# A change to a kernel

A Trainium2 kernel in raw Bass. Each change is traced through the code before it is run; then its result is given, and at the end why.

## The inputs

From the reference program:

~~~python
kernel_name = 'mk_sandwich_d1_jaxref_r8_128839'
_drawn_inputs = setup_inputs
def setup_inputs(seed: int=0):
    np.random.seed(seed)
    _w = jnp.asarray
    def _L0_attn_setup():
        import jax, jax.numpy as jnp
        import numpy as np
        INFTY_APPROX = 1e+30
        ROTARY_BASE = 10000.0
        ATTN_SCALE = 1.0 / 128.0
        def rope(x):
            T, D = (x.shape[-2], x.shape[-1])
            half = D // 2
            pos = jnp.arange(T, dtype=jnp.float32)[:, None]
            freqs = jnp.power(ROTARY_BASE, -jnp.arange(half, dtype=jnp.float32) / half)[None, :]
            rad = pos * freqs
            cos = jnp.cos(rad).astype(x.dtype)
            sin = jnp.sin(rad).astype(x.dtype)
            even, odd = jnp.split(x, 2, axis=-1)
            r_even = even * cos - odd * sin
            r_odd = even * sin + odd * cos
            return jnp.concatenate([r_even, r_odd], axis=-1)
        key = jax.random.key(seed)
        ks = jax.random.split(key, 5)
        B, T, M, H, D = (2, 256, 256, 16, 128)
        stddev = M ** (-0.5)
        return {'x': jax.random.normal(ks[0], (B, T, M), dtype=jnp.float32), 'wq': stddev * jax.random.normal(ks[1], (M, H, D), dtype=jnp.float32), 'wk': stddev * jax.random.normal(ks[2], (M, H, D), dtype=jnp.float32), 'wv': stddev * jax.random.normal(ks[3], (M, H, D), dtype=jnp.float32), 'wo': stddev * jax.random.normal(ks[4], (H, D, M), dtype=jnp.float32)}
    _L0_attn_in = _L0_attn_setup()
    def _L0_ffn_setup():
        import jax, jax.numpy as jnp
        import numpy as np
        ALPHA = 1.702
        LIMIT = 7.0
        TOP_K = 4
        B, S, H = (1, 128, 256)
        E, D = (16, 256)
        key = jax.random.key(seed)
        ks = jax.random.split(key, 7)
        s = 0.02
        return {'hidden_states': jax.random.normal(ks[0], (B, S, H), dtype=jnp.float32), 'router_weight': jax.random.normal(ks[1], (E, H), dtype=jnp.float32) * s, 'router_bias': jax.random.normal(ks[2], (E,), dtype=jnp.float32) * s, 'gate_up_proj': jax.random.normal(ks[3], (E, H, 2 * D), dtype=jnp.float32) * s, 'gate_up_proj_bias': jax.random.normal(ks[4], (E, 2 * D), dtype=jnp.float32) * s, 'down_proj': jax.random.normal(ks[5], (E, D, H), dtype=jnp.float32) * s, 'down_proj_bias': jax.random.normal(ks[6], (E, H), dtype=jnp.float32) * s}
    _L0_ffn_in = _L0_ffn_setup()
    _d = {'L0_attn_x': _L0_attn_in['x'], 'L0_attn_wq': _L0_attn_in['wq'], 'L0_attn_wk': _L0_attn_in['wk'], 'L0_attn_wv': _L0_attn_in['wv'], 'L0_attn_wo': _L0_attn_in['wo'], 'L0_ffn_router_weight': _L0_ffn_in['router_weight'], 'L0_ffn_router_bias': _L0_ffn_in['router_bias'], 'L0_ffn_gate_up_proj': _L0_ffn_in['gate_up_proj'], 'L0_ffn_gate_up_proj_bias': _L0_ffn_in['gate_up_proj_bias'], 'L0_ffn_down_proj': _L0_ffn_in['down_proj'], 'L0_ffn_down_proj_bias': _L0_ffn_in['down_proj_bias']}
    _x0 = _d['L0_attn_x']
    _d['L0_attn_x'] = jax.random.normal(jax.random.fold_in(jax.random.key(seed), 1), (4, 256, 256), dtype=_x0.dtype)
    del _x0
    return _d
def setup_inputs(seed=0):
    import zlib
    import numpy as np
    out = dict(_drawn_inputs(seed))
    spreads = {}
    factors = {}
    for name, (base, spread) in spreads.items():
        noise = np.random.default_rng([zlib.crc32(name.encode()), seed]).standard_normal(out[name].shape)
        drawn = base * np.exp(spread * noise) if base else spread * noise
        out[name] = jnp.asarray(drawn.astype(out[name].dtype))
    for name, factor in factors.items():
        out[name] = (out[name] * factor).astype(out[name].dtype)
    return out
~~~

## The kernel

This version passes the check below. Parts that the changes do not touch are left out, as marked.

~~~python
from contextlib import ExitStack
import numpy as np
import concourse.bass as bass
from concourse import mybir
F32 = mybir.dt.float32
F32R = mybir.dt.float32r
I32 = mybir.dt.int32
U32 = mybir.dt.uint32
ALU = mybir.AluOpType
ACT = mybir.ActivationFunctionType
AX_X = mybir.AxisListType.X
P = 128
B, T, M = 4, 256, 256
H, D = 16, 128
E, DF, TOP = 16, 256, 4
N = B * T
KM = M // P
TILES = N // P
SLOTS = B * H
LEAD = 4
# ... lines 21 to 26 left out
EARLY = ((N - T) * TOP - E * (P - 1) + P - 1) // P
# ... lines 28 to 35 left out
def block_kernel(nc, x_d, wq_d, wk_d, wv_d, wo_d, rw_d, rb_d, gu_d, gub_d, dn_d, dnb_d,
                 rope_cos_d, rope_sin_d, mask_d, ident_d, out_d):
    ctx = ExitStack()
    with ctx:
# ... lines 40 to 44 left out
        def part(name, shape, dt=F32):
            return scopes[-1].enter_context(nc.sbuf_tensor(name, shape, dt))
        x = sb("x", [P, TILES, M])
        xrow = sb("xrow", [P, TILES, ROW])
        xn = xrow[:, :, 0:M]
# ... lines 50 to 63 left out
        rwT = sb("rwT", [P, KM, E])
        rb = sb("rb", [P, E])
        blank = sb("blank", [P, ROW])
        before = sb("before", [P, P])
# ... lines 68 to 91 left out
        scopes.append(ExitStack())
        qk_h = part("qk_h", [P, H, 2, KM, D], F32R)
        qk_l = part("qk_l", [P, H, 2, KM, D], F32R)
        wv_h = part("wv_h", [P, H // 2, KM, 2 * D], F32R)
        wv_l = part("wv_l", [P, H // 2, KM, 2 * D], F32R)
        scopes.pop().close()
# ... lines 98 to 105 stand in the diff
        qkT = part("qkT", [P, QR, 2, T])
        score = part("score", [P, 2, P + T])
        row_bias = part("row_bias", [P, 2, 2])
        row_sum = part("row_sum", [P, 2, 2])
        row_rec = part("row_rec", [P, 2, 2])
# ... lines 111 to 116 stand in the diff
        wo_h = part("wo_h", [P, H, M], F32R)
        wo_l = part("wo_l", [P, H, M], F32R)
        scopes.append(ExitStack())
        raw_qk = [part(f"raw_qk{a}", [P, 2, KM, D]) for a in range(RAW)]
        raw_v = part("raw_v", [P, KM, 2 * D])
        raw_o = [part(f"raw_o{a}", [P, M]) for a in range(2)]
        scopes.pop().close()
        xT = part("xT", [P, KM, T])
# ... lines 125 to 139 left out
        xgT = sb("xgT", [P, XT, KM, P])
        gu_now = sb("gu_now", [P, 2, KM, 2, DF])
# ... lines 142 to 150 left out
        late_h = sb("late_h", [P, LATE, M], F32R)
        late_l = sb("late_l", [P, LATE, M], F32R)
        late_token = sb("late_token", [P, LATE, 2], I32)
        token = sb("token", [P, LATE])
        from_end = sb("from_end", [P, LATE, TILES])
        rows_d = nc.dram_tensor("rows_d", (BLANK + P, ROW), F32).ap()
# ... lines 157 to 163 stand in the diff
        ps_rank = [ps_spare[r + 1][:, 2 * E:4 * E] for r in range(B - 1)] + [bank[6][:, 0:2 * E]]
        ps_moeT = ps_spare[1:] + [bank[6]]
        ps_routeT = ps_spare[1:] + [bank[7]]
        ps_start = ps_spare[1:] + [bank[7]]
        ps_early_count = ps_spare[B - 1][:, 4 * E:5 * E]
        ps_early_table = ps_spare[B - 1]
        ps_count = bank[6][:, 2 * E:3 * E]
        ps_table = bank[6]
        ps_x = bank[0:2]
        ps_gu = bank[2:4]
        ps_y = bank[4:6]
        ps_out = [ps_y[i % 2] for i in range(TILE_MAX - 1)] + [ps_gu[TILE_MAX % 2]]
        ps_sum = bank[6:8] + bank[0:2]
# ... lines 177 to 204 left out
        pool_sin = sem("pool_sin")
# ... lines 206 to 217 left out
        act_pT = sem("act_pT")
        act_v = sem("act_v")
        act_oT = sem("act_oT")
# ... lines 221 to 234 left out
        dve_rope = sem("dve_rope")
        dve_max = sem("dve_max")
# ... lines 237 to 251 left out
        dve_table = sem("dve_table")
        dve_early_over = sem("dve_early_over")
        dve_early_plan = sem("dve_early_plan")
        dve_early_table = sem("dve_early_table")
# ... lines 256 to 263 left out
        pe_s = sem("pe_s")
        pe_pT = sem("pe_pT")
        pe_oT = sem("pe_oT")
        pe_v = sem("pe_v")
# ... lines 268 to 308 left out
        def entry(i, column):
            t, j = (early_table, i) if i < EARLY else (table, i - EARLY)
# ... lines 311 to 313 left out
        def _(sp):
# ... lines 315 to 335 left out
            def load_dn(e):
                sp.dma_start(dn_w[:, e, :, :], dn_rows[e]).then_inc(dma_dn, 16)
# ... lines 338 to 342 left out
            for h in range(RAW, H):
# ... lines 344 to 363 left out
            v_split(sp, H // 2 - 2)
            load_v(H // 2 - 1)
            for h in range(H - 4, H):
                sp.wait_ge(pool_o, h - 1)
                load_o(h)
            for j in range(H - 7, E * REGION // P // FILL_STEP):
# ... lines 370 to 376 left out
            for j in range(H // 2):
                sp.wait_ge(pe_qk, SLOTS - H + 2 * j + 2)
                load_gu(j)
                load_gu(E // 2 + j)
                if j == H // 2 - 1:
                    break
                sp.wait_ge(pe_v, (SLOTS - H) // 2 + j + 1)
                load_dn(j)
                load_dn(E // 2 + j)
            start_sum(2)
            def load_rows(i):
                row = sp.value_load(entry(i, 1), min_val=0, max_val=BLANK)
                if i >= XG:
                    sp.wait_ge(dma_sum[HOME[i - XG]], added(i - XG))
# ... lines 391 to 404 stand in the diff
            sp.wait_ge(dma_scatter, 16 * TILES * TOP)
            for i in range(EARLY, EARLY + 3):
                load_rows(i)
            start_sum(3)
            for i in range(EARLY + 3, EARLY + XG):
                load_rows(i)
# ... lines 411 to 413 left out
            for i in range(EARLY + XG, TILE_MAX):
                load_rows(i)
# ... lines 416 to 429 left out
        def _(pool):
# ... lines 431 to 448 left out
            def times_sine(n):
                pool.wait_ge(act_swap, n + 1)
                v = by_sin[:, n % 2, :].rearrange("p (b t) -> p b t", b=2)
                pool.tensor_tensor(v, v, rope_sin[:, :].unsqueeze(1).broadcast_to([P, 2, T]), ALU.mult).then_inc(pool_sin, 1)
# ... lines 453 to 459 left out
            def tables(part):
# ... lines 461 to 475 left out
                else:
                    pool.wait_ge(pool_table, 8)
                    pool.iota(xrow[:, :, TOKEN:TOKEN + 1].bitcast(I32), [[P, TILES], [0, 1]], base=0, channel_multiplier=1).then_inc(pool_table, 1)
                    pool.tensor_scalar(before[:, :], mask[:, P:T], 0.0, None, ALU.is_lt).then_inc(pool_table, 1)
                    pool.tensor_scalar(up_to[:, :, :], up_to[:, :, :], 0.0, None, ALU.is_ge).then_inc(pool_table, 1)
                    pool.memset(tile_edge[:, 0:1], -1.0).then_inc(pool_table, 1)
            power("x", 0)
# ... lines 483 to 490 stand in the diff
            low_qk(5)
            times_sine(3)
            low_o(0)
            pool.memset(blank[:, :], 0.0).then_inc(pool_blank, 1)
            pool.wait_ge(pool_blank, 1)
            pool.iota(blank[:, TOKEN:TOKEN + 1].bitcast(I32), [[0, 1]], base=N, channel_multiplier=1).then_inc(pool_blank, 1)
            for n in range(SLOTS):
                b, h = n // H, n % H
                if b == 0 and h >= 1 and h + 5 < H:
                    low_qk(h + 5)
                if n + LEAD < SLOTS:
                    times_sine(n + LEAD)
                if b == 0:
                    if h + 1 < H:
                        low_o(h + 1)
                    if h % 2 == 1 and h // 2 + 2 < H // 2:
# ... lines 507 to 554 left out
            for i in range(2, EARLY):
                add_rows(i)
            pool.wait_ge(dma_start, 16 * B)
            for i in range(EARLY, LAST):
# ... lines 559 to 562 left out
        def _(sc):
            def copy(out, in_):
                return sc.activation(out, in_, ACT.Copy)
            def high_qk(h):
                sc.wait_ge(dma_qk[h % RAW], 32 * (h // RAW) + 32)
                copy(qk_h[:, h, :, :, :], raw_qk[h % RAW][:, :, :, :]).then_inc(act_qk, 1)
            def high_v(g):
                sc.wait_ge(dma_v, 16 * g + 16)
                copy(wv_h[:, g, :, :], raw_v[:, :, :]).then_inc(act_wv, 1)
            def swap(n):
                sc.wait_ge(pe_qk, n + 1)
                if n >= 2:
                    sc.wait_ge(dve_rope, n - 1)
                copy(by_sin[0:64, n % 2, :], ps_qk[n % 2][64:128, :])
                copy(by_sin[64:128, n % 2, :], ps_qk[n % 2][0:64, :]).then_inc(act_swap, 1)
            def softmax_exp(n):
                sc.wait_ge(dve_max, n + 1)
                if n >= 2:
                    sc.wait_ge(pe_pT, n - 1)
                for i, (lo, hi) in enumerate([(0, P), (P, P + T)]):
                    e = sc.activation(prob[:, n % 2, lo:hi], score[:, n % 2, lo:hi], ACT.Exp,
                                      bias=row_bias[:, n % 2, i:i + 1], scale=-1.0,
                                      accum_out=row_sum[:, n % 2, i:i + 1])
                e.then_inc(act_exp, 1)
            def values(m):
                sc.wait_ge(pe_v, m + 1)
                if m >= 2:
                    sc.wait_ge(pe_oT, 2 * m - 2)
                copy(V[:, m % 2, :, :], ps_v[:, :].rearrange("p (s c) -> p s c", s=2)).then_inc(act_v, 1)
            def oT_high(n):
# ... lines 593 to 602 stand in the diff
                for i in range(2):
                    m = sc.activation(out[:, 2 * u + i, :], src[:, 2 * u + i, :], ACT.Identity,
                                      bias=shift[:, 2 * n + i:2 * n + i + 1], scale=rstd[:, 2 * n + i:2 * n + i + 1])
                    if each_tile is not None:
                        m.then_inc(each_tile, 1)
                if each_tile is None:
                    m.then_inc(act_norm, 1)
# ... lines 610 to 615 left out
            def xT_high(b):
                sc.wait_ge(pe_xT, b + 1)
                if b >= 2:
                    sc.wait_ge(pe_qk, H * (b - 1))
                    sc.wait_ge(pe_v, H // 2 * (b - 1))
                copy(xT_h[:, b % 2, :, :], ps_spare[b - 1][:, :].rearrange("p (k t) -> p k t", k=KM)).then_inc(act_xT, 1)
            def moeT_out(r):
                sc.wait_ge(pe_moeT, r + 1)
                if r:
                    sc.wait_ge(pe_logits, r)
                copy(xT[:, :, :], ps_moeT[r][:, :].rearrange("p (k t) -> p k t", k=KM)).then_inc(act_moeT, 1)
# ... lines 627 to 631 left out
            def routeT_out(r):
                sc.wait_ge(pe_routeT, r + 1)
                if r:
                    sc.wait_ge(pe_start, r)
                copy(routeT[:, :], ps_routeT[r][0:E, 0:2 * P]).then_inc(act_routeT, 1)
            def start_out(r):
# ... lines 638 to 640 left out
                copy(started[:, :, :], ps_start[r][:, :].rearrange("p (s m) -> p s m", s=2)).then_inc(act_start, 1)
            def load_table(function, c):
                sc.wait_ge(dma_ident, 16)
                sc.activation(idle[:, c:c + 1], ident[:, 0:1], function)
            def xgT_out(i):
                sc.wait_ge(pe_xgT, i + 1)
                if i >= XT:
                    sc.wait_ge(pe_gu, i - XT + 1)
                copy(xgT[:, i % XT, :, :], ps_x[i % 2][:, 0:KM * P].rearrange("p (k t) -> p k t", k=KM)).then_inc(act_xgT, 1)
            def gelu(i):
                sc.wait_ge(dve_gate, i + 1)
                if i >= 2:
                    sc.wait_ge(dve_act, i - 1)
                sc.activation(glu[:, i % 2, :, :], gate[:, i % 2, :, :], ACT.Gelu_apprx_sigmoid).then_inc(act_glu, 1)
            def place_gu(i):
                e = sc.value_load(entry(i, 0), min_val=0, max_val=E - 1)
                if i >= 2:
                    sc.wait_ge(pe_gu, i - 1)
                copy(gu_now[:, i % 2, 1, :, :], gu_w[:, bass.ds(e, 1), 1, :].rearrange("p o (d s) -> p (o s) d", s=2)).then_inc(act_gu, 1)
                return e
            def weigh(i, e):
                sc.wait_ge(pe_y, i + 1)
                if i >= LAST:
                    sc.activation(late_h[:, i - LAST, :], ps_out[i][:, 0:M], ACT.Copy,
                                  scale=xg[:, i % XG, bass.ds(e + M, 1)]).then_inc(act_y, 1)
                    return
                if i >= YR:
                    sc.wait_ge(dma_sum[HOME[i - YR]], added(i - YR))
                sc.activation(y[:, i % YR, :], ps_out[i][:, 0:M], ACT.Copy,
                              scale=xg[:, i % XG, bass.ds(e + M, 1)]).then_inc(act_y, 1)
            sc.dma_start(ident[:, :], ident_d).then_inc(dma_ident, 16)
# ... lines 672 to 682 stand in the diff
            high_qk(3)
            swap(1)
            values(0)
            high_v(1)
            swap(2)
            high_qk(4)
            swap(3)
# ... lines 690 to 696 stand in the diff
                if n + LEAD < SLOTS:
                    swap(n + LEAD)
                probT_out(n)
                if b == 0:
                    if h + 6 < H:
                        high_qk(h + 6)
                    if h % 2 == 0 and h // 2 + 2 < H // 2:
                        high_v(h // 2 + 2)
                    if h in (4, 5, 6):
                        normalise("x", h - 3, xn, x)
                if b < B - 1 and h == 9:
                    xT_high(b + 1)
                if b >= 1:
                    if h == 3:
                        normalise("b", b - 1, xn, x)
                    if h == 5:
                        if b == 1:
                            qk_split(sc, H - 1)
                            v_split(sc, H // 2 - 1)
                            sc.wait_ge(pool_o, H)
                        moeT_out(b - 1)
                    if h == 6:
                        expo_out(b - 1)
                    if h == (12 if b < B - 1 else 10):
                        routeT_out(b - 1)
                    if h == (13 if b < B - 1 else 11):
# ... lines 723 to 773 stand in the diff
                    xgT_out(i + 1)
                if i < TILE_MAX:
                    gelu(i)
                if i > EARLY:
                    weigh(i - 2, experts[i - 2])
                if EARLY + 4 <= i < EARLY + 8:
                    shift_x(i - EARLY - 4)
# ... lines 781 to 792 left out
        def _(dve):
# ... lines 794 to 812 left out
            def xT_low(b, ps):
                dve.wait_ge(act_xT, b + 1)
                dve.tensor_tensor(xT_l[:, b % 2, :, :], ps[:, :].rearrange("p (k t) -> p k t", k=KM),
                                  xT_h[:, b % 2, :, :].bitcast(F32), ALU.subtract).then_inc(dve_xT, 1)
            def cosine(n):
                dve.wait_ge(act_swap, n + 1)
                v = ps_qk[n % 2][:, :].rearrange("p (b t) -> p b t", b=2)
                dve.tensor_tensor(v, v, rope_cos[:, :].unsqueeze(1).broadcast_to([P, 2, T]), ALU.mult).then_inc(dve_cos, 1)
            def rotate(n):
                dve.wait_ge(pool_sin, n + 1)
                dve.wait_ge(dve_cos, n + 1)
                if n >= QR:
                    dve.wait_ge(pe_s, n - QR + 1)
                dve.tensor_tensor(qkT[:, n % QR, :, :].rearrange("p w t -> p (w t)"), ps_qk[n % 2][:, :], by_sin[:, n % 2, :],
                                  ALU.add).then_inc(dve_rope, 1)
            def row_max(n):
                dve.wait_ge(pe_s, n + 1)
                if n >= 2:
                    dve.wait_ge(act_exp, n - 1)
                dve.memset(row_sum[:, n % 2, :], 0.0)
                for i, (lo, hi) in enumerate([(0, P), (P, P + T)]):
                    m = dve.tensor_tensor_reduce(score[:, n % 2, lo:hi], ps_s[:, lo:hi], mask[:, P:T] if i == 0 else mask[:, :],
                                                 -1.0 / D, FILL, ALU.add, ALU.min, row_bias[:, n % 2, i:i + 1])
                m.then_inc(dve_max, 1)
            def normalise_prob(n):
                dve.wait_ge(act_exp, n + 1)
                dve.reciprocal(row_rec[:, n % 2, :], row_sum[:, n % 2, :]).then_inc(dve_rec, 1)
                dve.wait_ge(dve_rec, n + 1)
                for i, (lo, hi) in enumerate([(0, P), (P, P + T)]):
                    m = dve.tensor_scalar(prob[:, n % 2, lo:hi], prob[:, n % 2, lo:hi], row_rec[:, n % 2, i:i + 1],
                                          None, ALU.mult)
# ... lines 844 to 850 stand in the diff
                row_stats(ps_r[r % 2][:, :].rearrange("p (s m) -> p s m", s=2), "a", r, 0)
            def residual(r):
                n = NORMS.index(("a", r))
                dve.wait_ge(pool_rstd, n + 1)
                for i in range(2):
                    m = dve.scalar_tensor_tensor(out=x[:, 2 * r + i, :], in0=ps_r[r % 2][:, i * M:(i + 1) * M],
                                                 scalar=rstd[:, 2 * n + i:2 * n + i + 1], in1=x[:, 2 * r + i, :],
                                                 op0=ALU.mult, op1=ALU.add)
                m.then_inc(dve_taken, 1)
                dve.wait_ge(dve_taken, r + 1)
                row_stats(x, "b", r)
            def small_tables():
# ... lines 863 to 866 left out
                dve.tensor_copy(rwT[:, :, :], small[:, 4 * E:6 * E].rearrange("p (k e) -> p k e", k=KM)).then_inc(dve_small, 1)
# ... lines 868 to 929 left out
            def leave_out_early():
                chain(dve.tensor_scalar(before_end[:, :], before_end[:, :], float(EARLY), 0.0, ALU.add, ALU.max))
# ... lines 932 to 938 left out
            def early_table_out():
                dve.wait_ge(pe_early_table, 1)
                dve.tensor_copy(early_table[0:1, 0:2 * P], ps_early_table[0:1, 0:2 * P]).then_inc(dve_early_table, 1)
# ... lines 942 to 958 left out
            def table_out():
                dve.wait_ge(pe_table, 1)
                dve.tensor_copy(table[0:1, 0:2 * P], ps_table[0:1, 0:2 * P]).then_inc(dve_table, 1)
# ... lines 962 to 971 left out
            def place_gu(i):
                e = dve.value_load(entry(i, 0), min_val=0, max_val=E - 1)
                if i >= 2:
                    dve.wait_ge(pe_gu, i - 1)
                dve.tensor_copy(gu_now[:, i % 2, 0, :, :],
                                gu_w[:, bass.ds(e, 1), 0, :].rearrange("p o (d s) -> p (o s) d", s=2)).then_inc(dve_gu, 1)
                return e
            def clamp(i, e):
# ... lines 980 to 992 left out
            def gated(i):
                dve.wait_ge(act_glu, i + 1)
                dve.wait_ge(dve_up, i + 1)
                if i >= AR:
                    dve.wait_ge(pe_y, i - AR + 1)
                dve.scalar_tensor_tensor(out=act[:, i % AR, :, :], in0=up[:, i % 2, :, :], scalar=1.0 + LIMIT,
                                         in1=glu[:, i % 2, :, :], op0=ALU.min, op1=ALU.mult).then_inc(dve_act, 1)
            dve.memset(qkT[:, 0, :, :], 0.0).then_inc(dve_idle, 1)
            dve.wait_ge(dma_x[0], 16)
            row_stats(x, "x", 0)
            low_qk(0)
            xT_low(0, ps_s)
            low_qk(1)
# ... lines 1006 to 1015 stand in the diff
            rotate(2)
            cosine(3)
# ... lines 1018 to 1024 stand in the diff
                if n + 1 < SLOTS:
                    normalise_prob(n + 1)
                if b == 0:
                    if h + 1 < H:
                        high_o(h + 1)
# ... lines 1030 to 1034 left out
                if b >= 1:
                    if h == 1:
                        attn_stats(b - 1)
                    if h == 2:
                        residual(b - 1)
# ... lines 1040 to 1042 left out
                        share(b - 1)
                        place(b - 1)
                if b == B - 1:
                    if h == 8:
                        count_early()
                    if h == 9:
# ... lines 1049 to 1056 stand in the diff
                    row_max(n + 2)
# ... lines 1058 to 1084 stand in the diff
            plan_tiles()
            clamp(5, experts[5])
            gated(5)
            experts[7] = place_gu(7)
            table_out()
            clamp(6, experts[6])
            gated(6)
# ... lines 1092 to 1101 stand in the diff
                dve.wait_ge(dve_token, 1)
                dve.tensor_tensor(from_end[:, :, :], full_edge[:, :].unsqueeze(1).broadcast_to([P, LATE, TILES]),
                                  token[:, :].unsqueeze(2).broadcast_to([P, LATE, TILES]), ALU.subtract).then_inc(dve_token, 1)
                dve.wait_ge(dve_token, 2)
            def which_token(j, u):
                tiles = slice(2 * u, 2 * u + 2)
# ... lines 1108 to 1114 left out
            for i in range(EARLY, TILE_MAX):
                if i + 1 < TILE_MAX:
                    experts[i + 1] = place_gu(i + 1)
                clamp(i, experts[i])
                gated(i)
                if i == EARLY + 10:
                    token_rows()
                if EARLY + 10 < i <= EARLY + 10 + 4 * LATE:
                    which_token((i - EARLY - 11) // 4, (i - EARLY - 11) % 4)
                if i - 2 >= LAST:
                    late_low(i - 2 - LAST, experts[i - 2])
            for j in range(LATE - 2, LATE):
                late_low(j, experts[LAST + j])
# ... lines 1128 to 1150 left out
        def _(pe):
# ... lines 1152 to 1157 left out
            def qk_chunk(n):
                b, h = n // H, n % H
# ... lines 1160 to 1163 left out
                if n >= 2:
                    pe.wait_ge(dve_rope, n - 1)
                for w in range(2):
                    m = product(ps_qk[n % 2][:, w * T:(w + 1) * T],
                                [(qk_h[:, h, w, k, :], qk_l[:, h, w, k, :], xT_h[:, b % 2, k, :], xT_l[:, b % 2, k, :])
                                 for k in range(KM)])
                m.then_inc(pe_qk, 1)
            def v_half(m, s):
                b, g = m // (H // 2), m % (H // 2)
# ... lines 1173 to 1180 left out
                v = product(ps_v[:, s * T:(s + 1) * T], [(xT_h[:, b % 2, k, cols], xT_l[:, b % 2, k, cols], wv_h[:, g, k, :], wv_l[:, g, k, :])
                                                         for k in range(KM)])
                if s == 1:
                    v.then_inc(pe_v, 1)
            def scores(n):
                pe.wait_ge(dve_rope, n + 1)
                if n:
                    pe.wait_ge(dve_max, n)
                pe.matmul(ps_s[:, 0:P], qkT[:, n % QR, 0, 0:P], qkT[:, n % QR, 1, 0:P], start=True, stop=True)
                pe.matmul(ps_s[:, P:P + T], qkT[:, n % QR, 0, P:T], qkT[:, n % QR, 1, :],
                          start=True, stop=True).then_inc(pe_s, 1)
            def turn_prob(n):
                pe.wait_ge(dve_norm, n + 1)
                if n:
                    pe.wait_ge(act_pT, n)
                for i in range(3):
                    m = pe.transpose(ps_pT[:, i * P:(i + 1) * P], prob[:, n % 2, i * P:(i + 1) * P], ident[:, :])
                m.then_inc(pe_pT, 1)
            def weigh_values(n):
# ... lines 1200 to 1210 stand in the diff
                pe.wait_ge(dve_oT, n + 1)
                if b == 0:
                    pe.wait_ge(pool_o, h + 1)
                if b == 1 and h == 0:
                    pe.wait_ge(dve_xT, 2)
                if b >= 2 and h == 0:
                    pe.wait_ge(act_start, b - 1)
                for s in range(2):
                    m = product(ps_r[b % 2][:, s * M:(s + 1) * M],
                                [(oT_h[:, n % 2, s * P:(s + 1) * P], oT_l[:, n % 2, s * P:(s + 1) * P], wo_h[:, h, :], wo_l[:, h, :])],
                                first=(h == 0 and s == 0), last=(h == H - 1))
                m.then_inc(pe_r, 1)
            def turn_rows(u, ps):
                for s in range(2):
                    for k in range(KM):
                        m = pe.transpose(ps[:, k * T + s * P:k * T + (s + 1) * P], xn[:, 2 * u + s, k * P:(k + 1) * P], ident[:, :])
# ... lines 1227 to 1234 left out
            def turn_moe(r):
                pe.wait_ge(act_norm, APPLIED.index(("b", r)) + 1)
                pe.wait_ge(dve_taken, r + 1)
                turn_rows(r, ps_moeT[r]).then_inc(pe_moeT, 1)
            def small_tables():
# ... lines 1240 to 1244 left out
                for k in range(KM):
                    m = pe.transpose(small[:, (4 + k) * E:(5 + k) * E], rw[:, k * P:(k + 1) * P], ident[0:E, 0:E])
                m.then_inc(pe_small, 1)
            def router_logits(r):
                pe.wait_ge(act_moeT, r + 1)
                pe.wait_ge(dve_small, 1)
                if r == B - 1:
                    pe.wait_ge(dve_taken, B)
                for t in range(2):
                    for k in range(KM):
                        m = pe.matmul(ps_logits[r][:, t * E:(t + 1) * E], xT[:, k, t * P:(t + 1) * P], rwT[:, k, :],
                                      start=(k == 0), stop=(k == KM - 1))
                m.then_inc(pe_logits, 1)
            def ranks(r):
                tiles = slice(2 * r, 2 * r + 2)
                pe.wait_ge(pool_table, 12)
                pe.wait_ge(dve_earlier, r + 1)
                pe.matmul(ps_rank[r], before[:, :], chosen[:, tiles, :].rearrange("p t e -> p (t e)"), start=True, stop=False)
                pe.matmul(ps_rank[r], ones[:, :], earlier[:, tiles, :].rearrange("p t e -> p (t e)"),
                          start=False, stop=True).then_inc(pe_rank, 1)
# ... lines 1265 to 1273 left out
            def counts():
                pe.wait_ge(dve_earlier, B)
                pe.matmul(ps_count, ones[:, :], earlier[:, TILES, :], start=True, stop=True).then_inc(pe_count, 1)
            def turn_route(r):
# ... lines 1278 to 1294 left out
            def keep_busy(lhs, rhs, count, out=bank[4]):
# ... lines 1296 to 1302 left out
            def turn_tile(i):
                pe.wait_ge(dma_xg[i % XG], 16 * (i // XG + 1))
                if i >= 2:
                    pe.wait_ge(act_xgT, i - 1)
                for k in range(KM):
                    m = pe.transpose(ps_x[i % 2][:, k * P:(k + 1) * P], xg[:, i % XG, k * P:(k + 1) * P], ident[:, :])
                m.then_inc(pe_xgT, 1)
            def gate_up(i):
# ... lines 1311 to 1315 left out
                for s in range(2):
                    for r in range(2):
                        for k in range(KM):
                            m = pe.matmul(ps_gu[i % 2][:, (2 * s + r) * P:(2 * s + r + 1) * P],
                                          gu_now[:, i % 2, k, s, r * P:(r + 1) * P],
                                          xgT[:, i % XT, k, :], start=(k == 0), stop=(k == KM - 1))
# ... lines 1322 to 1340 left out
            turn_rows(0, ps_s).then_inc(pe_xT, 1)
            qk_chunk(0)
            qk_chunk(1)
            v_half(0, 0)
            v_half(0, 1)
            qk_chunk(2)
# ... lines 1347 to 1369 stand in the diff
                    small_tables()
                if b >= 1:
                    if h == 4:
                        turn_moe(b - 1)
                    if h == 5:
                        router_logits(b - 1)
                    if h == 6:
                        if b == B - 1:
                            early_counts()
                        ranks(b - 1)
                if b == B - 1 and h == 12:
                    early_plan()
                if b < B - 1 and h == 8:
                    turn_x(b + 1)
                if b >= 1:
                    if h == (11 if b < B - 1 else 9):
                        turn_route(b - 1)
# ... lines 1387 to 1413 stand in the diff
            turn_tile(7)
            gate_up(6)
            table_rows()
            down(5)
            start_sums(B - 1)
            turn_tile(8)
            gate_up(7)
            down(6)
            gate_up(8)
            down(7)
            pe.wait_ge(dve_table, 1)
            turn_tile(EARLY)
            for i in range(EARLY, TILE_MAX + 2):
                if i + 1 < TILE_MAX:
                    turn_tile(i + 1)
                if i < TILE_MAX:
                    gate_up(i)
                if i > EARLY:
# ... lines 1432 to 1456 left out
def _tables():
    half = D // 2
    freqs = np.power(np.float32(10000.0), -np.arange(half, dtype=np.float32) / np.float32(half)).astype(np.float32)
    rad = (freqs[:, None] * np.arange(T, dtype=np.float32)[None, :]).astype(np.float32)
    cos, sin = np.cos(rad).astype(np.float32), np.sin(rad).astype(np.float32)
    mask = np.zeros((P, T), np.float32)
# ... lines 1463 to 1469 left out
def kernel(**inputs):
# ... lines 1471 to 1478 left out
    args.append(nc.dram_tensor("out_0_dram", (B, T, M), F32, kind="ExternalOutput").ap())
# ... lines 1480 to 1482 left out
~~~

## The check

Each version is built for the chip and then run in the instruction-level simulator with its race detector on. The run must end, and the outputs must be finite and agree with the reference within bounds. A version can fail by a data race, a semaphore race, a deadlock, NaN or inf, wrong values, a read of memory that it has not written, or a refusal by the build. The simulator fills memory that was never written with NaN and refuses most reads of bytes that still belong to an earlier tile.

## Change 1, to the kernel above

~~~diff
--- before.py
+++ after.py
@@ -98,8 +98,8 @@
         gu_w = sb("gu_w", [P, E, KM, 2 * DF])
         dn_w = sb("dn_w", [P, E, 2, M])
         scopes.append(ExitStack())
-        xT_h = part("xT_h", [P, 2, KM, T], F32R)
-        xT_l = part("xT_l", [P, 2, KM, T], F32R)
+        xT_parts = part("xT_parts", [P, 2, 2, KM, T], F32R)
+        xT_h, xT_l = xT_parts[:, :, 0, :, :], xT_parts[:, :, 1, :, :]
         rope_cos = part("rope_cos", [P, T])
         rope_sin = part("rope_sin", [P, T])
         by_sin = part("by_sin", [P, 2, 2 * T])
@@ -111,6 +111,7 @@
         mask = part("mask", [P, T])
         prob = part("prob", [P, 2, P + T])
         probT = part("probT", [P, P + T])
+        turned = [probT[:, :]] * (SLOTS - 1) + [score[:, 0, :]]
         V = part("V", [P, 2, 2, 2 * D])
         oT_h = part("oT_h", [P, 2, T], F32R)
         oT_l = part("oT_l", [P, 2, T], F32R)
@@ -157,7 +158,9 @@
         sum_d = [nc.dram_tensor(f"sum{i}_d", (N + P, M), F32).ap() for i in range(SUMS)]
         bank = [ctx.enter_context(nc.psum_tensor(f"bank{i}", [P, 512], F32)) for i in range(8)]
         ps_qk = bank[0:2]
-        ps_s, ps_pT, ps_oT, ps_v = bank[2:6]
+        ps_s, ps_pT = bank[2:4]
+        ps_v = bank[5]
+        ps_oT = [bank[4]] * (SLOTS - 1) + [bank[5]]
         ps_r = bank[6:8]
         ps_spare = [bank[6 + (u + 1) % 2] for u in range(B)]
         ps_logits = [ps_spare[r + 1][:, 0:2 * E] for r in range(B - 1)] + [bank[7][:, 0:2 * E]]
@@ -391,14 +394,14 @@
                 sp.dma_start(xg[:, i % XG, :], rows_d[bass.ds(row, P), :]).then_inc(dma_xg[i % XG], 16)
             sp.wait_ge(dve_early_table, 1)
             sp.wait_ge(dma_scatter, 16 * (TILES - 2) * TOP)
-            sp.wait_ge(pe_v, SLOTS // 2)
-            sp.wait_ge(pool_sin, SLOTS)
-            sp.wait_ge(dve_rope, SLOTS)
-            sp.wait_ge(pe_s, SLOTS)
+            sp.wait_ge(pe_v, (SLOTS - H) // 2)
             for i in range(3):
                 load_rows(i)
             load_dn(H // 2 - 1)
             load_dn(E - 1)
+            sp.wait_ge(pe_v, SLOTS // 2)
+            sp.wait_ge(pool_sin, SLOTS)
+            sp.wait_ge(dve_rope, SLOTS)
             for i in range(3, EARLY):
                 load_rows(i)
             sp.wait_ge(dve_table, 1)
@@ -483,8 +486,8 @@
             low_qk(2)
             pool.wait_ge(dma_rope, 32)
             times_sine(0)
+            times_sine(1)
             low_qk(3)
-            times_sine(1)
             low_v(1)
             times_sine(2)
             low_qk(4)
@@ -593,10 +596,10 @@
                 sc.wait_ge(pe_oT, n + 1)
                 if n >= 2:
                     sc.wait_ge(pe_r, n - 1)
-                copy(oT_h[:, n % 2, :], ps_oT[:, 0:T]).then_inc(act_oT, 1)
+                copy(oT_h[:, n % 2, :], ps_oT[n][:, 0:T]).then_inc(act_oT, 1)
             def probT_out(n):
                 sc.wait_ge(pe_pT, n + 1)
-                copy(probT[:, :], ps_pT[:, 0:P + T]).then_inc(act_pT, 1)
+                copy(turned[n], ps_pT[:, 0:P + T]).then_inc(act_pT, 1)
             def normalise(kind, u, out, src, each_tile=None):
                 n = NORMS.index((kind, u))
                 sc.wait_ge(pool_shift, n + 1)
@@ -672,11 +675,11 @@
             sc.dma_start(rope_cos[:, :], rope_cos_d).then_inc(dma_rope, 16)
             sc.dma_start(rope_sin[:, :], rope_sin_d).then_inc(dma_rope, 16)
             sc.dma_start(mask[:, :], mask_d).then_inc(dma_mask, 16)
+            normalise("x", 0, xn, x)
             high_qk(0)
-            normalise("x", 0, xn, x)
-            high_qk(1)
             sc.wait_ge(pe_xT, 1)
             copy(xT_h[:, 0, :, :], ps_s[:, :].rearrange("p (k t) -> p k t", k=KM)).then_inc(act_xT, 1)
+            high_qk(1)
             high_v(0)
             high_qk(2)
             swap(0)
@@ -690,7 +693,7 @@
             high_qk(5)
             softmax_exp(0)
             softmax_exp(1)
-            for n in range(SLOTS):
+            for n in range(SLOTS - 3):
                 b, h = n // H, n % H
                 if n % 2 == 0 and n:
                     values(n // 2)
@@ -723,51 +726,58 @@
                         start_out(b - 1)
                 if n + 2 < SLOTS:
                     softmax_exp(n + 2)
-                if n + 3 == SLOTS:
-                    load_table(ACT.Gelu_apprx_sigmoid, 0)
-                if n == SLOTS - 1:
-                    sc.wait_ge(dve_early_table, 1)
-                    sc.wait_ge(dma_gu, 16 * E)
-                    xgT_out(0)
-                    experts = {0: place_gu(0)}
                 oT_high(n)
             def place_tile(i):
                 experts[i] = place_gu(i)
                 xgT_out(i)
+            probT_out(SLOTS - 3)
+            softmax_exp(SLOTS - 1)
+            oT_high(SLOTS - 3)
+            values(SLOTS // 2 - 1)
+            probT_out(SLOTS - 2)
+            sc.wait_ge(dve_early_table, 1)
+            sc.wait_ge(dma_gu, 16 * E)
+            experts = {0: place_gu(0)}
+            probT_out(SLOTS - 1)
+            oT_high(SLOTS - 2)
+            xgT_out(0)
+            oT_high(SLOTS - 1)
             place_tile(1)
+            load_table(ACT.Gelu_apprx_sigmoid, 0)
+            place_tile(2)
             gelu(0)
-            place_tile(2)
             place_tile(3)
             gelu(1)
             normalise("b", B - 1, xn, x)
+            weigh(0, experts[0])
+            moeT_out(B - 1)
             gelu(2)
-            moeT_out(B - 1)
-            weigh(0, experts[0])
             weigh(1, experts[1])
-            gelu(3)
+            place_tile(4)
             load_table(ACT.Exp, 1)
-            place_tile(4)
             expo_out(B - 1)
             load_table(ACT.Gelu_apprx_sigmoid, 2)
             weigh(2, experts[2])
             place_tile(5)
+            gelu(3)
             gelu(4)
             weigh(3, experts[3])
+            routeT_out(B - 1)
             place_tile(6)
-            routeT_out(B - 1)
             gelu(5)
             weigh(4, experts[4])
             place_tile(7)
             gelu(6)
-            place_tile(8)
             weigh(5, experts[5])
             start_out(B - 1)
+            place_tile(8)
             gelu(7)
             weigh(6, experts[6])
+            sc.wait_ge(dve_table, 1)
+            experts[EARLY] = place_gu(EARLY)
             gelu(8)
             weigh(7, experts[7])
-            sc.wait_ge(dve_table, 1)
-            place_tile(EARLY)
+            xgT_out(EARLY)
             for i in range(EARLY, TILE_MAX + 2):
                 if i + 1 < TILE_MAX:
                     experts[i + 1] = place_gu(i + 1)
@@ -844,7 +854,7 @@
                 m.then_inc(dve_norm, 1)
             def oT_low(n):
                 dve.wait_ge(act_oT, n + 1)
-                dve.tensor_tensor(oT_l[:, n % 2, :], ps_oT[:, 0:T], oT_h[:, n % 2, :].bitcast(F32),
+                dve.tensor_tensor(oT_l[:, n % 2, :], ps_oT[n][:, 0:T], oT_h[:, n % 2, :].bitcast(F32),
                                   ALU.subtract).then_inc(dve_oT, 1)
             def attn_stats(r):
                 dve.wait_ge(pe_r, H * (r + 1))
@@ -1006,10 +1016,10 @@
             low_v(0)
             dve.wait_ge(dma_rope, 32)
             cosine(0)
+            rotate(0)
+            cosine(1)
+            rotate(1)
             high_o(0)
-            cosine(1)
-            rotate(0)
-            rotate(1)
             dve.wait_ge(dma_mask, 16)
             row_max(0)
             cosine(2)
@@ -1018,7 +1028,7 @@
             row_max(1)
             normalise_prob(0)
             rotate(3)
-            for n in range(SLOTS):
+            for n in range(SLOTS - 3):
                 b, h = n // H, n % H
                 if n >= 1:
                     oT_low(n - 1)
@@ -1049,8 +1059,6 @@
                         plan_early()
                     if h == 10:
                         leave_out_early()
-                    if h == 13:
-                        early_table_out()
                 if b < B - 1 and h == 10:
                     xT_low(b + 1, ps_spare[b])
                 if n + 2 < SLOTS:
@@ -1058,27 +1066,35 @@
                 if n + LEAD < SLOTS:
                     cosine(n + LEAD)
                     rotate(n + LEAD)
+            early_table_out()
+            oT_low(SLOTS - 4)
+            row_max(SLOTS - 1)
+            normalise_prob(SLOTS - 2)
+            normalise_prob(SLOTS - 1)
+            oT_low(SLOTS - 3)
             dve.wait_ge(dma_gu, 16 * E)
             experts = {0: place_gu(0)}
+            oT_low(SLOTS - 2)
+            experts[1] = place_gu(1)
             oT_low(SLOTS - 1)
-            experts[1] = place_gu(1)
+            attn_stats(B - 1)
+            dve.wait_ge(pe_pT, SLOTS)
             clamp(0, experts[0])
-            attn_stats(B - 1)
             experts[2] = place_gu(2)
+            residual(B - 1)
             clamp(1, experts[1])
+            gated(0)
             experts[3] = place_gu(3)
-            residual(B - 1)
-            gated(0)
             gated(1)
             clamp(2, experts[2])
+            gated(2)
             experts[4] = place_gu(4)
-            gated(2)
-            clamp(3, experts[3])
             choose(B - 1)
-            gated(3)
             share(B - 1)
             place(B - 1)
+            clamp(3, experts[3])
             experts[5] = place_gu(5)
+            gated(3)
             clamp(4, experts[4])
             gated(4)
             experts[6] = place_gu(6)
@@ -1092,10 +1108,10 @@
             experts[8] = place_gu(8)
             clamp(7, experts[7])
             gated(7)
+            dve.wait_ge(dve_table, 1)
+            experts[EARLY] = place_gu(EARLY)
             clamp(8, experts[8])
             gated(8)
-            dve.wait_ge(dve_table, 1)
-            experts[EARLY] = place_gu(EARLY)
             def token_rows():
                 dve.wait_ge(dma_token, 16 * LATE)
                 dve.tensor_copy(token[:, :], late_token[:, :, 0]).then_inc(dve_token, 1)
@@ -1200,11 +1216,11 @@
                 a, v = n % 2, n // 2 % 2
                 pe.wait_ge(act_pT, n + 1)
                 pe.wait_ge(act_v, n // 2 + 1)
-                if n:
+                if 0 < n < SLOTS - 1:
                     pe.wait_ge(dve_oT, n)
-                pe.matmul(ps_oT[:, 0:T], V[:, v, 0, a * D:(a + 1) * D], probT[:, 0:T], start=True, stop=False,
+                pe.matmul(ps_oT[n][:, 0:T], V[:, v, 0, a * D:(a + 1) * D], turned[n][:, 0:T], start=True, stop=False,
                           skip_group_check=True)
-                pe.matmul(ps_oT[:, P:T], V[:, v, 1, a * D:(a + 1) * D], probT[:, T:T + P], start=False, stop=True,
+                pe.matmul(ps_oT[n][:, P:T], V[:, v, 1, a * D:(a + 1) * D], turned[n][:, T:T + P], start=False, stop=True,
                           skip_group_check=True).then_inc(pe_oT, 1)
             def output_rows(n):
                 b, h = n // H, n % H
@@ -1347,23 +1363,14 @@
             scores(0)
             qk_chunk(3)
             scores(1)
-            for n in range(SLOTS):
+            for n in range(SLOTS - 3):
                 b, h = n // H, n % H
                 if n + LEAD < SLOTS:
                     qk_chunk(n + LEAD)
-                early = n > SLOTS - LEAD
-                if early and n + 2 < SLOTS:
-                    scores(n + 2)
                 turn_prob(n)
                 if n >= 1:
                     output_rows(n - 1)
-                if n == SLOTS - 1:
-                    pe.wait_ge(dve_early_table, 1)
-                    pe.wait_ge(dve_rope, SLOTS)
-                    pe.wait_ge(dve_max, SLOTS)
-                    turn_tile(0)
-                if not early:
-                    scores(n + 2)
+                scores(n + 2)
                 if n // 2 + 1 < SLOTS // 2:
                     v_half(n // 2 + 1, n % 2)
                 if b == 0 and h == 4:
@@ -1387,27 +1394,40 @@
                     if h == (12 if b < B - 1 else 10):
                         start_sums(b - 1)
                 weigh_values(n)
+            scores(SLOTS - 1)
+            turn_prob(SLOTS - 3)
+            output_rows(SLOTS - 4)
+            weigh_values(SLOTS - 3)
+            v_half(SLOTS // 2 - 1, 1)
+            turn_prob(SLOTS - 2)
+            output_rows(SLOTS - 3)
+            turn_prob(SLOTS - 1)
+            weigh_values(SLOTS - 2)
+            pe.wait_ge(dve_rope, SLOTS)
+            turn_tile(0)
+            weigh_values(SLOTS - 1)
+            output_rows(SLOTS - 2)
             turn_tile(1)
+            output_rows(SLOTS - 1)
             gate_up(0)
-            output_rows(SLOTS - 1)
             turn_tile(2)
             gate_up(1)
             turn_tile(3)
             gate_up(2)
-            gate_up(3)
             pe.wait_ge(dma_dn, 16 * E)
             down(0)
+            turn_moe(B - 1)
             down(1)
-            turn_moe(B - 1)
+            router_logits(B - 1)
             turn_tile(4)
-            router_logits(B - 1)
+            gate_up(3)
+            counts()
+            ranks(B - 1)
             down(2)
             turn_tile(5)
-            counts()
-            ranks(B - 1)
             gate_up(4)
+            turn_route(B - 1)
             down(3)
-            turn_route(B - 1)
             turn_tile(6)
             gate_up(5)
             down(4)
~~~

### Trace

1. Hunks in diff order.
 - xT_h and xT_l become views of xT_parts [P,2,2,KM,T], grouped by batch parity.
 - turned[63] becomes score[:,0,:]; the other 63 entries stay probT.
 - ps_oT becomes a list: bank 4, and bank 5 for slot 63.
 - SP tail: waits before load_rows(0..2), load_dn(7) and load_dn(15) change; the pe_s wait goes.
 - Pool: times_sine(1) moves ahead of low_qk(3).
 - ACT: oT_high and probT_out use the lists; the prologue is reordered; the loop stops at 61 trips with a written tail; the tile phase is reordered.
 - DVE: oT_low uses the list; prologue, tail and tile phase are reordered; early_table_out leaves h == 13; a pe_pT wait is added before clamp(0).
 - PE: weigh_values drops its dve_oT wait for n = 63; the loop stops at 61 trips with a written tail; the tile phase is reordered.

2. Constants: SLOTS = 4*16 = 64, KM = 2, TILES = 8. EARLY = ((1024-256)*4 - 16*127 + 127)//128 = 1167//128 = 9.

3. xT views. xT_parts holds 2*2*2*256*4 = 8192 bytes, the same total as the two old tensors. Parity 0 takes bytes 0..4095 and parity 1 takes 4096..8191. `xT_h[:, b % 2, k, :]` still gives [P,T] with a contiguous last dim, so the operands remain legal.

4. Does turned[63] clobber live scores? Slot 0 of score was last filled by row_max(62) and read by softmax_exp(62). probT_out(63) waits pe_pT 64. turn_prob(63) waits dve_norm 64, and normalise_prob(63) waits act_exp 64. The exp of slot 62 is finished by then, and row_max(63) writes slot 1. The shape is [P,384], as for probT. What xgT and gu_now overlay depends on left-out allocations, so that part stays open.

5. Bank 5 for slot 63. weigh_values(63) waits `act_v, n // 2 + 1` = 32, so values(31) has read ps_v. Dropping the dve_oT wait is harmless for bank 4, because slot 63 writes bank 5. down(0) into bank 4 follows output_rows(62), which waits dve_oT 63; down(1) into bank 5 follows output_rows(63), which waits dve_oT 64. Both reuses are ordered.

6. Banks 0 to 3 in the PE tail. turn_tile(0) writes bank 0 after dve_rope 64, the last use of ps_qk. The removed dve_max 64 wait guarded bank 2, but dve_norm 64 reaches it: normalise_prob(63) follows act_exp 64, which followed dve_max 64. Bank 3 is last read by probT_out(63), and weigh_values(63) waits act_pT 64 before gate_up(1) follows on PE.

7. Tail deadlock check, in PE order. The loop ends at n = 60 with scores(62), v_half(31,0), early_plan at h = 12 and weigh_values(60).
 - DVE: early_table_out needs pe_early_table from that trip; then oT_low(60), row_max(63) with pe_s 64, and normalise_prob(62) and (63).
 - ACT: probT_out(61) needs pe_pT 62, softmax_exp(63) needs dve_max 64, oT_high(61) needs pe_oT 62, values(31) needs pe_v 32, probT_out(62) needs pe_pT 63.
 - PE: turn_prob(62) needs dve_norm 63 and act_pT 62; output_rows(61) needs dve_oT 62; turn_prob(63) needs dve_norm 64 and act_pT 63.
 Each producer stands ahead of its consumer, and ACT's dve_early_table wait is met early. No cycle shows among the printed waits.

8. Trip counts: PE's v_half(31,1), formerly at n = 61, now follows weigh_values(61). ACT's values(31), formerly at n = 62, is written out. DVE covers oT_low 60..63 and normalise_prob 62..63. Nothing is lost.

9. SP, first trips. The loop's last trip waits pe_qk 48 + 14 + 2 = 64 at j = 7 and breaks before load_dn(7). Its last pe_v wait, at j = 6, is 24 + 6 + 1 = 31. The new `pe_v, (SLOTS - H) // 2` = 24 therefore adds nothing. Are load_rows(0..2) safe at pe_v 31? v_half(31,·) belongs to batch 3, parity 1, bytes 4096 upward; if xg starts where xT_parts did, three rows need ROW up to 341 floats to stay below that. The xg allocation is left out, though the regrouping by parity serves exactly this use.

10. SP, the loads that follow: `load_dn(H // 2 - 1)` and `load_dn(E - 1)` write dn_w[:,7] and dn_w[:,15]. What lay there? The scope with qk_h, qk_l, wv_h, wv_l closes directly before gu_w and dn_w. qk_h is 16*2*2*128*4 = 32768 bytes, as is qk_l; wv_h is 8*2*256*4 = 16384, as is wv_l. gu_w is 16*2*512*4 = 65536, exactly the two qk tensors. dn_w is 32768, exactly the two wv tensors.

11. One dn_w expert is 2*256*4 = 2048 bytes and one wv_h group is 2*256*4 = 2048. So dn_w[:,7] is wv_h[:,7] and dn_w[:,15] is wv_l[:,7]. The loop shows the same pairing: load_dn(j) and load_dn(8 + j) come after pe_v 24 + j + 1, the end of group j's last use. For j = 7 that is pe_v 32.

12. Who reads group 7 last? v_half(31,s), with g = 31 % 8 = 7, reads `wv_h[:, g, k, :], wv_l[:, g, k, :]`; only s = 1 raises pe_v to 32. The old code waited `pe_v, SLOTS // 2` before the two loads. The new code puts that wait after them.

13. Does another wait cover it? dve_early_table follows pe_early_table, raised at n = 60, while v_half(31,1) stands later, after scores(63), turn_prob(61), output_rows(60) and weigh_values(61). early_table_out sits before oT_low(60), so it depends on none of these. dma_scatter 96 concerns the first three batches. pe_qk 64 and pe_v 31 are earlier. load_rows(0..2) adds only value_loads, and load_dn contains only its dma_start. The Trainium skill's DMA page gives the completion semaphore as the author's ordering tool; no semaphore links v_half(31,1) to these writes.

14. Timing on the natural schedule: output_rows(60) needs oT_low(60), which follows early_table_out on DVE. The signal that releases SP therefore comes before PE can reach v_half(31,1). The DMAs may land before or during that read.

15. Remaining SP items: dropping pe_s matters only if rows 3..8 reach qkT, 14336 bytes in; nine rows of about 1.1 KB end near 10 KB. The added pe_pT 64 before clamp(0) only tightens.

16. Forecast: the unordered write of dn_w[:,7] and dn_w[:,15] against v_half(31,1)'s read of wv_h and wv_l group 7 should be reported as a data race. Wrong values would be its consequence. The unseen overlays rank below it.

Verdict before the run: it fails with a data race (chance of passing: 4 in 100).

### Result

The version failed with a data race.

~~~text
RaceCondition: Single-core race (core 0)
WRITE(dn_w) without proper synchronization with prior op READ(wv_h) which is PE instruction #2022, but this WRITE is only synchronized with PE instructions through #2004. The current op is SDMA packets on HWDGE queue of SP (qSPDynamicHW) engines 0,1,2,3,4,5,6,7,8,9,10,11,12,13,14,15 (#136 on engine 0).
Prior Instruction I-10728 :  PE Matmult out=[dt.float32@bank5_set+256:[[512, 128], [1, 256]]] in=[dt.float32r@wv_h_set+3584:[[4096, 128], [1, 256]], dt.float32r@xT_parts_set+1664:[[2048, 128], [1, 128]]] start_tensor_calc=False stop_tensor_calc=False tile_size=(128, 128) tile_position=(0, 0) 
Current Instruction I-283 :  SP DMACopy out=[dt.float32@dn_w_set+3584:[[8192, 128], [256, 2], [1, 256]]] in=[dt.float32@in_L0_ffn_down_proj_dram_set+458752:[[256, 128], [32768, 2], [1, 256]]] queue=qSPDynamicHW mode=Copy oob_is_err=True cce_op=AluOpType.bypass single_packet=False ant_dge_precooked=True  update:S[dma_dn]+=16
~~~

## Trying a fix

Steps 10 to 13 found it: `dn_w_set+3584` is expert 7, `load_dn(H // 2 - 1)`; `wv_h_set+3584` is group 7, and `bank5_set+256` marks `v_half(31, 1)`. Both `load_dn` calls need `pe_v` 32 first. Rows 0 to 2 can stay ahead of that wait.

~~~diff
--- before.py
+++ after.py
@@ -398,7 +398,7 @@
             for i in range(3):
                 load_rows(i)
+            sp.wait_ge(pe_v, SLOTS // 2)
             load_dn(H // 2 - 1)
             load_dn(E - 1)
-            sp.wait_ge(pe_v, SLOTS // 2)
             sp.wait_ge(pool_sin, SLOTS)
             sp.wait_ge(dve_rope, SLOTS)
~~~

`pe_v` reaches 32 only with `v_half(31, 1)`, the last reader of group 7 in both `wv_h` and `wv_l`, so both writes become ordered. No deadlock follows: that product needs neither these loads nor a tile row. Counts and space are unchanged. The remaining risk is a hidden fault in left-out overlays, such as `xgT` or `gu_now` over `score`; rows 0 to 2 came before the reported write and were not flagged. Chance of passing: 86 in 100.

The patched version passed the check.

The pass confirms the cure: both `load_dn` calls now follow group 7's last read, and the order added is only what that read needs. What it gives up is their place ahead of `pe_v` 32; rows 0 to 2 keep theirs, which rests on left-out allocations that the run bears out. The change's other hunks passed together, none tested alone, and the patched version was not run on a chip.

## Why change 1 failed

The rule that decides the case is on the Trainium skill's architecture page: engines are independent and synchronize only through semaphores, and unsynced concurrent access to the same memory is a real hazard. Before the change, `sp.wait_ge(pe_v, SLOTS // 2)` stood ahead of `load_rows` and so ahead of both loads. A chip could load new weights under the running matmul (not run).

The trace in hindsight. Steps 10 to 13 reached the real cause. Step 13 is false in one number: "dma_scatter 96" should be 384, since `16 * (TILES - 2) * TOP` is 16*6*4; its conclusion stands. Step 15's "about 1.1 KB" per row is a guess, because `ROW` is left out, and step 9's placement of `xg` rests on left-out lines. The patched version keeps the early `load_rows`, the dropped `pe_s` wait and `turned[63]`, so in the simulator those doubts close. No second fault showed.

To carry over. To carry over: when a wait is moved past DMA loads into a buffer that overlays a closed scope, match each load's offset to the old tensor's slice and, where a compute engine reads that slice last, find which semaphore count ends that read; that count, or something that implies it, must still stand ahead of the load.
